# A change to a kernel

A Trainium2 kernel in Tile for eight cores. Each change is traced through the code before it is run; then its result is given, and at the end why.

## The inputs

From the reference program:

~~~python
kernel_name = 'mk_sandwich_d1_jaxref_r4_da7661'
~~~

The reference program's inputs, by name, type and shape, before any split over the cores:

~~~text
L0_attn_x: bfloat16 [2, 4096, 256]
L0_attn_ln1_w: bfloat16 [256]
L0_attn_ln1_b: bfloat16 [256]
L0_attn_Wqk: bfloat16 [64, 256]
L0_attn_bqk: bfloat16 [64]
L0_attn_Wv: bfloat16 [512, 256]
L0_attn_bv: bfloat16 [512]
L0_attn_Wg: bfloat16 [512, 256]
L0_attn_bg: bfloat16 [512]
L0_attn_Wo: bfloat16 [256, 512]
L0_attn_bo: bfloat16 [256]
L0_attn_ln2_w: bfloat16 [256]
L0_attn_ln2_b: bfloat16 [256]
L0_attn_gamma: bfloat16 [4, 64]
L0_attn_beta: bfloat16 [4, 64]
L0_attn_pos_emb: bfloat16 [65]
L0_ffn_wg: bfloat16 [32, 256]
L0_ffn_w1: bfloat16 [32, 256, 256]
L0_ffn_w2: bfloat16 [32, 256, 256]
L0_ffn_w3: bfloat16 [32, 256, 256]
L0_ffn_sw1: bfloat16 [256, 256]
L0_ffn_sw2: bfloat16 [256, 256]
L0_ffn_sw3: bfloat16 [256, 256]
~~~

## The kernel

This version passes the check below.

~~~python
import numpy as np
import ml_dtypes
import concourse.bass as bass
import concourse.tile as tile
from concourse import mybir
from concourse.libnrt import PhysicalAddress, get_dma_mask_from_physical, logical_to_physical_core_id
BF = mybir.dt.bfloat16
F16 = mybir.dt.float16
I32 = mybir.dt.int32
U32 = mybir.dt.uint32
F32 = mybir.dt.float32
ACT = mybir.ActivationFunctionType
OP = mybir.AluOpType
AX = mybir.AxisListType
EPS = 1e-5
ALL = [list(range(8))]
CAP = 1280.0
PARTS = [(0, 2), (2, 8)]
BS = [64, 128]
NOV = [15, 23]
UNC = [5, 12]
NST = [32 * b // 128 for b in BS]
NSB = [NST[p] + NOV[p] for p in range(2)]
def input_shard_spec():
    return {"L0_attn_x": ("core_a", ("core_b", "hbm"), None)}
def _consts():
    bf = ml_dtypes.bfloat16
    half = 32
    pos = np.arange(4096, dtype=np.float32)
    inv = (np.float32(10000.0) ** (-np.arange(half, dtype=np.float32) / np.float32(half))).astype(np.float32)
    ang = (pos[None, :] * inv[:, None]).astype(np.float32)
    s, c = np.sin(ang), np.cos(ang)
    cs = np.concatenate([c, c, -s, s], 0)
    i64 = np.eye(64, dtype=np.float32)
    j2 = np.block([[i64, i64], [i64, i64]])
    tri = (np.arange(128)[:, None] < np.arange(128)[None, :]).astype(np.float32)
    oh = np.zeros((65, 128), np.float32)
    for k in range(127):
        oh[min(abs(k - 63), 32), k] = 1.0
    fl = np.zeros((64, 128), np.float32)
    for j in range(128):
        fl[63 - (j % 64), j] = 1.0
    mask = np.full((128, 128), -1e30, np.float32)
    mask[:64, :64] = 0
    mask[64:, 64:] = 0
    fl2 = np.zeros((128, 128), np.float32)
    fl2[:64] = fl
    oh2 = np.zeros((128, 128), np.float32)
    oh2[:65] = oh
    cb = np.concatenate([np.eye(128, dtype=np.float32), j2, tri, fl2, oh2], 1)
    er = np.arange(32, dtype=np.float32)
    sb = [np.tile(np.concatenate([er * b + 1, 32 * b - b - er * b])[None], (128, 1)) for b in BS]
    cf = np.concatenate([np.arange(128, dtype=np.float32)[:, None], mask] + sb, 1)
    nt = PARTS[1][1] - PARTS[1][0]
    rid = ((np.arange(nt)[None, :, None] * 128 + np.arange(128)[:, None, None]) * 4 + np.arange(4)[None, None, :]).astype(np.int32)
    zr = np.zeros((128, 258), np.float16)
    zr[:, 256:258] = np.full((128, 1), 1 << 24, np.int32).view(np.float16)
    return dict(
        cs=cs.astype(bf), cb=cb.astype(bf), cf=cf, rid=rid.reshape(128, nt * 4), zr=zr.view(np.int32),
        lt=(np.arange(8)[None, :] < np.arange(8)[:, None]).astype(np.float32),
    )
def kernel(tc, ins, outs):
    nc = tc.nc
    out = outs[0]
    I = {k.replace("L0_", ""): v for k, v in ins.items()}
    V, S, G, T, Y = nc.vector, nc.scalar, nc.gpsimd, nc.tensor, nc.sync
    con = {k: nc.inline_tensor(v, name="c_" + k) for k, v in _consts().items()}
    from contextlib import ExitStack
    with ExitStack() as es:
        es.enter_context(nc.allow_low_precision(reason="16-bit kernel"))
        es.enter_context(nc.allow_non_contiguous_dma(reason="small vectors"))
        cp = es.enter_context(tc.sbuf_pool(name="cp", bufs=1))
        wk = es.enter_context(tc.sbuf_pool(name="wk", bufs=2))
        ps = es.enter_context(tc.psum_pool(name="ps", bufs=2))
        pm = es.enter_context(tc.psum_pool(name="pm", bufs=5))
        turn = [0, 0]
        def PA():
            turn[0] += 1
            return ps.tile([128, 512], F32, name="pa") if turn[0] % 3 == 0 else pm.tile([128, 512], F32, name="b")
        def PT(dt):
            turn[1] += 1
            if turn[1] % 2:
                return ps.tile([128, 4, 128], dt, name="pt", bufs=1)
            return pm.tile([128, 8, 128], dt, name="b")[:, 0:4]
        aps = es.enter_context(ExitStack())
        ap = aps.enter_context(tc.sbuf_pool(name="ap", bufs=1))
        wns = es.enter_context(ExitStack())
        wnp = wns.enter_context(tc.sbuf_pool(name="wnp", bufs=1))
        def ct(name, shape, dt=BF):
            return cp.tile(shape, dt, name=name)
        def at_(name, shape, dt=BF):
            return ap.tile(shape, dt, name=name)
        def wn_(name, shape, dt=BF):
            return wnp.tile(shape, dt, name=name)
        order = tc.manual_schedule(engines={mybir.EngineType.SP})
        order.__enter__()
        xs = ct("xs", [128, 8, 256])
        xv = I["attn_x"].rearrange("b (t p) d -> p (b t) d", p=128)
        Y.dma_start(out=xs[:, 0:4], in_=xv[:, 0:4])
        S.dma_start(out=xs[:, 4:8], in_=xv[:, 4:8])
        cb = ct("cb", [128, 640])
        Y.dma_start(out=cb[:], in_=con["cb"][:, :])
        ident, j2, tri = cb[:, 0:128], cb[:, 128:256], cb[:, 256:384]
        fl, oh = cb[0:64, 384:512], cb[0:65, 512:640]
        ra = wn_("ra", [8, 128])
        rb = wn_("rb", [9, 128])
        wqk = wn_("wqk", [64, 256])
        G.dma_start(out=wqk[:], in_=I["attn_Wqk"][:, :])
        Y.dma_start(out=ra[0:2], in_=I["attn_ln1_w"].rearrange("(c p) -> c p", p=128))
        Y.dma_start(out=ra[2:4], in_=I["attn_ln1_b"].rearrange("(c p) -> c p", p=128))
        Y.dma_start(out=ra[4:8], in_=I["attn_bg"].rearrange("(c p) -> c p", p=128))
        G.dma_start(out=rb[0:1, 0:64], in_=I["attn_bqk"].rearrange("(o d) -> o d", o=1))
        G.dma_start(out=rb[1:5, 0:64], in_=I["attn_gamma"][:, :])
        G.dma_start(out=rb[5:9, 0:64], in_=I["attn_beta"][:, :])
        wvn = wn_("wvn", [128, 4, 256])
        Y.dma_start(out=wvn[:], in_=I["attn_Wv"].rearrange("(c p) d -> p c d", p=128))
        pid_y = Y.partition_id()
        cs = at_("cs", [128, 1024])
        Y.dma_start(out=cs[:], in_=con["cs"][:, bass.ds((pid_y % 4) * 1024, 1024)])
        wgn = wn_("wgn", [128, 4, 256])
        G.dma_start(out=wgn[:], in_=I["attn_Wg"].rearrange("(c p) d -> p c d", p=128))
        rows = ct("rows", [1, 768])
        G.dma_start(out=rows[:, 0:512], in_=I["attn_bv"].rearrange("(o d) -> o d", o=1))
        pe = wn_("pe", [65, 1])
        Y.dma_start(out=pe[:], in_=I["attn_pos_emb"].rearrange("(p o) -> p o", o=1))
        cf = ct("cf", [128, 257], F32)
        Y.dma_start(out=cf[:], in_=con["cf"][:, :])
        iota, maskt = cf[:, 0:1], cf[:, 1:129]
        base1 = [cf[:, 129:161], cf[:, 193:225]]
        dbase = [cf[:, 161:193], cf[:, 225:257]]
        won = wn_("won", [128, 2, 512])
        G.dma_start(out=won[:], in_=I["attn_Wo"].rearrange("(c p) d -> p c d", p=128))
        wrn = wn_("wrn", [32, 256])
        Y.dma_start(out=wrn[:], in_=I["ffn_wg"][:, :])
        Y.dma_start(out=rows[:, 512:768], in_=I["attn_bo"].rearrange("(o d) -> o d", o=1))
        w2b = ct("w2b", [128, 2, 256])
        G.dma_start(out=w2b[:, 0], in_=I["attn_ln2_w"].rearrange("(o d) -> o d", o=1).broadcast_to([128, 256]))
        G.dma_start(out=w2b[:, 1], in_=I["attn_ln2_b"].rearrange("(o d) -> o d", o=1).broadcast_to([128, 256]))
        ltm = ct("ltm", [128, 8], F32)
        Y.dma_start(out=ltm[:], in_=con["lt"][bass.ds(pid_y, 1), :].broadcast_to([128, 8]))
        nt1 = PARTS[1][1] - PARTS[1][0]
        rid = ct("rid", [128, nt1 * 4], I32)
        Y.dma_start(out=rid[:], in_=con["rid"][:, :])
        zr = ct("zr", [128, 129], I32)
        G.dma_start(out=zr[:], in_=con["zr"][:, :])
        sw13 = ct("sw13", [128, 2, 512])
        sw2 = ct("sw2", [128, 2, 256])
        Y.dma_start(out=sw13[:, :, 0:256], in_=I["ffn_sw1"].rearrange("(c p) h -> p c h", p=128))
        Y.dma_start(out=sw13[:, :, 256:512], in_=I["ffn_sw3"].rearrange("(c p) h -> p c h", p=128))
        Y.dma_start(out=sw2[:], in_=I["ffn_sw2"].rearrange("(c p) h -> p c h", p=128))
        WD = [256, 258]
        xed = [nc.dram_tensor("xe%d" % p, [NSB[p] * 128, WD[p]], F16) for p in range(2)]
        flg = ct("flg", [128, 2], F32)
        flgi = ct("flgi", [1, 2], I32)
        y0d = nc.dram_tensor("y0d", [NSB[0] * 128, 256], BF)
        y1d = nc.dram_tensor("y1d", [nt1 * 512, 256], BF)
        zrh = zr[:].bitcast(F16)
        w13 = ct("w13", [128, 32, 2, 512])
        w2a = ct("w2a", [128, 32, 2, 256])
        def zero(p):
            for r0 in range(0, NSB[p], 4):
                m = min(4, NSB[p] - r0)
                Y.dma_start(out=xed[p][r0 * 128:(r0 + m) * 128, :].rearrange("(a b) d -> a b d", a=128), in_=zrh[:, 0:WD[p]].unsqueeze(1).broadcast_to([128, m, WD[p]]))
        def wload(e0, e1):
            for e in range(e0, e1):
                for nm, dst in (("w1", w13[:, e, :, 0:256]), ("w3", w13[:, e, :, 256:512]), ("w2", w2a[:, e])):
                    Y.dma_start(out=dst, in_=I["ffn_" + nm].rearrange("e (c p) h -> p e c h", p=128)[:, e])
        ones1 = ct("ones1", [1, 128])
        V.memset(ones1[:], 1.0)
        ones = ct("ones", [128, 128])
        V.memset(ones[:], 1.0)
        MAGIC = 8388608.0
        neg32 = ct("neg32", [128, 32], F32)
        V.memset(neg32[:], -MAGIC)
        nbx = ct("nbx", [128, 4, 33], F32)
        V.memset(nbx[:], MAGIC)
        epc = ct("epc", [128, 2], F32)
        V.memset(epc[:, 0:1], EPS)
        V.memset(epc[:, 1:2], EPS * EPS)
        id16 = ct("id16", [128, 128], F16)
        V.tensor_copy(id16[:], ident)
        def rsqrt(dst, src, n, eps_col=0, scale=1.0):
            t = wk.tile([128, 8], F32, name="rs", bufs=4)
            S.activation(t[:, 0:n], src, ACT.Sqrt, bias=epc[:, eps_col:eps_col + 1], scale=scale)
            V.reciprocal(dst, t[:, 0:n])
        def apart(key, inst):
            tc.declare_no_dep(inst.ins, group=key, reason="rows of one scatter group are distinct") if key in grouped else None
            grouped.add(key)
            tc.add_to_no_dep_group(key, inst.ins)
        grouped = set()
        dum = ct("dum", [128, 1], F32)
        def sqrt_table(after):
            S.activation(dum[:], after, ACT.Sqrt, scale=0.0, bias=epc[:, 0:1])
        def stats(src, dst):
            st = wk.tile([128, 6], F32, name="st", bufs=4)
            V.bn_stats(out=st[:], in_=src)
            V.bn_aggr(out=dst, in_=st[:])
        sqrt_table(epc[:, 0:1])
        wz = ct("wz", [128, 512])
        G.memset(wz[:], 0.0)
        for _ in range(3):
            pw = PA()
            for _ in range(4):
                T.matmul(pw[:], lhsT=wz[:, 0:128], rhs=wz[:], start=True, stop=True)
        V.tensor_copy(rb[:, 64:96], rb[:, 32:64])
        V.tensor_copy(rb[:, 96:128], rb[:, 0:32])
        svf = ct("svf", [128, 24], F32)
        pt = PT(BF)
        T.transpose(pt[:, 0, 0:8], ra[:], ident[0:8, 0:8])
        T.transpose(pt[:, 1, 0:9], rb[:], ident[0:9, 0:9])
        V.tensor_copy(svf[:, 0:8], pt[:, 0, 0:8])
        V.tensor_copy(svf[:, 8:17], pt[:, 1, 0:9])
        xn = ct("xn", [128, 8, 256], F16)
        hT = at_("hT", [128, 2, 1024], F16)
        mv = ct("mv", [128, 8, 2], F32)
        r1 = ct("r1", [128, 8], F32)
        for h in range(2):
            for t in range(h * 4, h * 4 + 4):
                stats(xs[:, t], mv[:, t])
            rsqrt(r1[:, h * 4:h * 4 + 4], mv[:, h * 4:h * 4 + 4, 1], 4, 1, 1.0 + EPS)
            for t in range(h * 4, h * 4 + 4):
                V.tensor_scalar(out=xn[:, t], in0=xs[:, t], scalar1=mv[:, t, 0:1], scalar2=r1[:, t:t + 1], op0=OP.subtract, op1=OP.mult)
            for c in range(2):
                pt = PT(F16)
                for j in range(4):
                    T.transpose(pt[:, j], xn[:, h * 4 + j, c * 128:(c + 1) * 128], id16[:])
                V.tensor_scalar(out=hT[:, c, h * 512:(h + 1) * 512], in0=pt.rearrange("p a b -> p (a b)"), scalar1=svf[:, c:c + 1], scalar2=svf[:, 2 + c:3 + c], op0=OP.mult, op1=OP.add)
        S.activation(dum[:], r1[:, 7:8], ACT.Silu, scale=0.0)
        def transpose_to(dst_fn, src_fn, n, npart=128):
            for b0 in range(0, n, 4):
                m = min(4, n - b0)
                pt = PT(BF)
                for j in range(m):
                    T.transpose(pt[:, j, 0:npart], src_fn(b0 + j), ident[0:npart, 0:npart])
                dst_fn(b0, m, pt)
        wqkT = at_("wqkT", [128, 2, 128])
        def qk_evac(b, m, pt):
            V.tensor_copy(wqkT[:, :, 0:64], pt[:, 0:2, 0:64])
            V.tensor_copy(wqkT[:, :, 64:96], pt[:, 0:2, 32:64])
            V.tensor_copy(wqkT[:, :, 96:128], pt[:, 0:2, 0:32])
        transpose_to(qk_evac, lambda j: wqk[:, j * 128:(j + 1) * 128], 2, npart=64)
        wvT = at_("wvT", [128, 2, 512])
        wgT = at_("wgT", [128, 2, 512])
        for nat, dst in ((wvn, wvT), (wgn, wgT)):
            transpose_to(lambda b, m, pt, dst=dst: S.copy(dst[:, b // 4].rearrange("p (c q) -> p c q", c=4), pt),
                         lambda j, nat=nat: nat[:, j % 4, (j // 4) * 128:(j // 4 + 1) * 128], 8)
        woT = at_("woT", [128, 4, 256])
        transpose_to(lambda b, m, pt: S.copy(woT[:, b // 2:b // 2 + 2].rearrange("p e (c q) -> p e c q", c=2), pt.rearrange("p (e c) q -> p e c q", c=2)),
                     lambda j: won[:, j % 2, (j // 2) * 128:(j // 2 + 1) * 128], 8)
        wrT = ct("wrT", [128, 2, 32])
        transpose_to(lambda b, m, pt: V.tensor_copy(wrT[:], pt[:, 0:2, 0:32]), lambda j: wrn[:, j * 128:(j + 1) * 128], 2, npart=32)
        dsc = nc.dram_tensor("posrow", [1, 128], BF)
        pr = PA()
        T.matmul(pr[0:1, 0:128], lhsT=pe[:], rhs=oh, start=True, stop=True)
        prow = at_("prow", [1, 128])
        V.tensor_copy(prow[:], pr[0:1, 0:128])
        G.dma_start(out=dsc[:, :], in_=prow[:])
        hank = at_("hank", [64, 128])
        for h in range(2):
            G.dma_start(out=hank[:, h * 64:(h + 1) * 64], in_=bass.AP(tensor=dsc, offset=0, ap=[[1, 64], [1, 64]]))
        zero(0)
        wload(0, 8)
        zero(1)
        wload(8, 32)
        wns.close()
        ap2 = aps.enter_context(tc.sbuf_pool(name="ap2", bufs=1))
        def ap2_(name, shape, dt=BF):
            return ap2.tile(shape, dt, name=name)
        qk2 = at_("qk2", [128, 1024], F16)
        for h in range(2):
            pq = PA()
            for c in range(2):
                T.matmul(pq[:], lhsT=wqkT[:, c], rhs=hT[:, c, h * 512:(h + 1) * 512], start=c == 0, stop=c == 1)
            S.activation(qk2[:, h * 512:(h + 1) * 512], pq[:], ACT.Silu, bias=svf[:, 8:9])
        hd = {}
        for i in (3, 2, 0, 1):
            t = at_("hd%d" % i, [128, 1024], F16)
            tmp = t
            V.tensor_scalar(out=tmp[:], in0=qk2[:], scalar1=svf[:, 9 + i:10 + i], scalar2=svf[:, 13 + i:14 + i], op0=OP.mult, op1=OP.add)
            V.tensor_tensor(out=t[:], in0=tmp[:], in1=cs[:], op=OP.mult)
            hd[i] = t
        vt = ap2_("vt", [128, 8, 512], F16)
        for t in range(8):
            pv = PA()
            for c in range(2):
                T.matmul(pv[:], lhsT=hT[:, c, t * 128:(t + 1) * 128], rhs=wvT[:, c], start=c == 0, stop=False)
            T.matmul(pv[:], lhsT=ones1[:], rhs=rows[:, 0:512], start=False, stop=True)
            S.activation(vt[:, t], pv[:], ACT.Silu)
        lk = at_("lk", [128, 8, 64], F16)
        pl = PA()
        for t in range(8):
            T.matmul(pl[:, t * 64:(t + 1) * 64], lhsT=hd[3][:, t * 128:(t + 1) * 128], rhs=j2[:, 0:64], start=True, stop=True)
        V.tensor_copy(lk[:].rearrange("p a b -> p (a b)"), pl[:])
        pk = PA()
        for t in range(8):
            T.matmul(pk[0:64], lhsT=lk[:, t], rhs=vt[:, t], start=t == 0, stop=t == 7)
        kvm = at_("kvm", [64, 512], F16)
        V.tensor_scalar(out=kvm[:], in0=pk[0:64], scalar1=1.0 / 4096, scalar2=None, op0=OP.mult)
        kva = ap2_("kva", [64, 8, 512], F16)
        with tc.collective(replica_groups=ALL, shared_outs=[kva[:]], sems=1) as cc:
            inc = cc.remote_dma_broadcast_einops(kva[:], kvm[:], remote_sem=cc.sems[0], repeat="R p f -> S p R f")
            cc.wait_inc(cc.sems[0], inc, acquire=[kva[:]])
        pb = PA()
        T.matmul(pb[:, 0:128], lhsT=fl, rhs=hank[:], start=True, stop=True)
        biasT = at_("biasT", [128, 128], F32)
        V.tensor_tensor(out=biasT[:], in0=pb[:, 0:128], in1=maskt, op=OP.add)
        kk2 = at_("kk2", [128, 1024], F16)
        at = at_("at", [128, 8, 128])
        for h in range(2):
            pkk = PA()
            T.matmul(pkk[:], lhsT=j2, rhs=hd[2][:, h * 512:(h + 1) * 512], start=True, stop=True)
            V.tensor_copy(kk2[:, h * 512:(h + 1) * 512], pkk[:])
        for h in range(2):
            psc = PA()
            for j in range(4):
                t = h * 4 + j
                T.matmul(psc[:, j * 128:(j + 1) * 128], lhsT=kk2[:, t * 128:(t + 1) * 128], rhs=hd[0][:, t * 128:(t + 1) * 128], start=True, stop=True)
            sc = at_("sc%d" % h, [128, 4, 128], F32)
            V.scalar_tensor_tensor(out=sc[:], in0=psc[:].rearrange("p (a b) -> p a b", a=4), scalar=1.0 / 64, in1=biasT[:].unsqueeze(1).broadcast_to([128, 4, 128]), op0=OP.mult, op1=OP.add)
            V.scalar_tensor_tensor(out=at[:, h * 4:h * 4 + 4], in0=sc[:], scalar=0.0, in1=sc[:], op0=OP.max, op1=OP.mult)
        gT = ap2_("gT", [128, 4, 1024], F16)
        for ec in range(4):
            for h in range(2):
                pg = PA()
                for c in range(2):
                    T.matmul(pg[:], lhsT=wgT[:, c, ec * 128:(ec + 1) * 128], rhs=hT[:, c, h * 512:(h + 1) * 512], start=c == 0, stop=c == 1)
                S.activation(gT[:, ec, h * 512:(h + 1) * 512], pg[:], ACT.Silu, bias=svf[:, 4 + ec:5 + ec])
        pks = PA()
        b4 = (T.partition_id() // 4) * 4
        for r in range(4):
            T.matmul(pks[:], lhsT=j2[0:64, :], rhs=kva[:, bass.ds(b4 + r, 1), :].rearrange("p a b -> p (a b)"), start=r == 0, stop=r == 3)
        kvs = at_("kvs", [128, 512], F16)
        V.tensor_copy(kvs[:], pks[:])
        pdT = gT[:].bitcast(BF)
        mvs = ct("mvs", [128, 3, 8, 2], F32)
        rr = ct("rr", [128, 3, 8], F32)
        nm = ct("nm", [128, 3, 8], F32)
        lg = ct("lg", [128, 8, 32], F32)
        ml = ct("ml", [128, 8, 32], F32)
        mk = ct("mk", [128, 8, 32])
        posS = ct("posS", [128, 8, 32], F32)
        sl = ct("sl", [128, 8, 32], F32)
        s8 = ct("s8", [128, 8, 8], F32)
        t8 = ct("t8", [128, 8, 8], F32)
        ix = ct("ix", [128, 8, 4], U32)
        cntp = ct("cntp", [128, 2, 32], F32)
        er = []
        MAGIC = 8388608.0
        def negmr(dst, m, r):
            V.scalar_tensor_tensor(out=dst, in0=m, scalar=-1.0, in1=r, op0=OP.mult, op1=OP.mult)
        x1 = xs[:].bitcast(F16)
        xfT = xn[:].rearrange("p t d -> p (t d)").rearrange("p (c q) -> p c q", c=2)
        xfa = ct("xfa", [128, 2, 256], F16)
        xq1 = ct("xq1", [128, 2, 4, 258], F16)
        xqb = []
        xqs = lambda t: xq1[:, t - 2] if t < 4 else xqb[0][:, t - 4]
        xw = lambda t: xfa[:, t] if t < 2 else xqs(t)[:, 0, 0:256]
        G.tensor_copy(xq1[:, :, :, 256:258].bitcast(I32).rearrange("p t k o -> p (t k o)"), rid[:, 0:8])
        pas = {}
        def attend(h):
            for ec in range(4):
                po = PA() if h == 0 else pm.tile([128, 512], F32, name="b")
                T.matmul(po[:], lhsT=kvs[:, ec * 128:(ec + 1) * 128], rhs=hd[1][:, h * 512:(h + 1) * 512], start=True, stop=False)
                for j in range(4):
                    t = h * 4 + j
                    T.matmul(po[:, j * 128:(j + 1) * 128], lhsT=vt[:, t, ec * 128:(ec + 1) * 128], rhs=at[:, t], start=False, stop=j == 3)
                V.tensor_tensor(out=pdT[:, ec, h * 512:(h + 1) * 512], in0=po[:], in1=gT[:, ec, h * 512:(h + 1) * 512], op=OP.mult)
        def outproj(h):
            pr = ps.tile([128, 512], F32, name="pa") if h < 2 else pm.tile([128, 512], F32, name="b")
            pr = pr[:].rearrange("p (j d) -> p j d", j=2)
            for j in range(2):
                t = h * 2 + j
                for ec in range(4):
                    T.matmul(pr[:, j], lhsT=pdT[:, ec, t * 128:(t + 1) * 128], rhs=woT[:, ec], start=ec == 0, stop=False)
                T.matmul(pr[:, j], lhsT=ones1[:], rhs=rows[:, 512:768], start=False, stop=True)
            pas[h] = pr
        def ln2(h):
            pr = pas[h]
            tl = range(h * 2, h * 2 + 2)
            H = slice(h * 2, h * 2 + 2)
            for j, t in enumerate(tl):
                stats(pr[:, j], mvs[:, 0, t])
            rsqrt(rr[:, 0, H], mvs[:, 0, H, 1], 2)
            negmr(nm[:, 0, H], mvs[:, 0, H, 0], rr[:, 0, H])
            ob = wk.tile([128, 2, 256], F16, name="ob", bufs=4)
            for j, t in enumerate(tl):
                S.activation(ob[:, j], pr[:, j], ACT.Identity, bias=nm[:, 0, t:t + 1], scale=rr[:, 0, t:t + 1])
            return ob
        first = {}
        def order_after(a, b):
            tc.add_manual_dep(a.ins, b.ins.name, mybir.DependencyInfo(mybir.DependencyClass.NoSync, mybir.DependencyReason.DATA))
        def warm(n, name):
            for _ in range(n):
                pw = pm.tile([128, 512], F32, name="b")
                tr = T.matmul(pw[:], lhsT=wz[:, 0:128], rhs=wz[:], start=True, stop=True)
                tc.keep_in_program_order(tr)
        lasts = []
        st8 = {}
        for p in range(2):
            st8[p] = dict(off=base1[p], dcur=dbase[p], cap=None, capn=None, tot=None, ebs=[])
        def chain(h):
            p = 0 if h * 2 < PARTS[0][1] else 1
            ta, tb = h * 2, h * 2 + 2
            pa0, last = PARTS[p][0], tb == PARTS[p][1]
            n = 2
            ob = first[h]
            tl = range(ta, tb)
            H = P = slice(ta, tb)
            V.tensor_tensor(out=ob[:], in0=ob[:], in1=w2b[:, 0].unsqueeze(1).broadcast_to([128, 2, 256]), op=OP.mult)
            V.tensor_tensor(out=ob[:], in0=ob[:], in1=w2b[:, 1].unsqueeze(1).broadcast_to([128, 2, 256]), op=OP.add)
            for j, t in enumerate(tl):
                stats(ob[:, j], mvs[:, 1, t])
            rsqrt(rr[:, 1, H], mvs[:, 1, H, 1], 2)
            for j, t in enumerate(tl):
                V.scalar_tensor_tensor(out=x1[:, t], in0=ob[:, j], scalar=rr[:, 1, t:t + 1], in1=xs[:, t], op0=OP.mult, op1=OP.add)
            for j, t in enumerate(tl):
                stats(x1[:, t], mvs[:, 2, t])
            rsqrt(rr[:, 2, H], mvs[:, 2, H, 1], 2)
            negmr(nm[:, 1, H], mvs[:, 2, H, 0], rr[:, 2, H])
            for j, t in enumerate(tl):
                xwi = S.activation(xw(t), x1[:, t], ACT.Identity, bias=nm[:, 1, t:t + 1], scale=rr[:, 2, t:t + 1])
                if h == 3:
                    order_after(xwi, st_["xT"])
                if p == 1:
                    Y.dma_start(out=xqs(t)[:, 1:4, 0:256], in_=xqs(t)[:, 0:1, 0:256].broadcast_to([128, 3, 256]))
            negmr(nm[:, 2, H], mvs[:, 1, H, 0], rr[:, 1, H])
            pt = ps.tile([128, 4, 128], F16, name="pt", bufs=1)
            for c in range(2):
                for j, t in enumerate(tl):
                    tr = T.transpose(pt[:, c * 2 + j], xw(t)[:, c * 128:(c + 1) * 128], id16[:])
                    if h == 3 and c == 0 and j == 0:
                        order_after(tr, st_["mm"])
            S.copy(xfT[:, :, h * 256:(h + 1) * 256], pt[:].rearrange("p (c j) q -> p c (j q)", c=2))
            plg = ps.tile([128, n, 32], F32, name="pa")
            for t in tl:
                for c in range(2):
                    T.matmul(plg[:, t - ta], lhsT=xfT[:, c, t * 128:(t + 1) * 128], rhs=wrT[:, c], start=c == 0, stop=c == 1)
            if h == 2:
                warm(6, "a")
            gm = wk.tile([128, n, 8], F32, name="gm")
            S.copy(lg[:, P], plg[:])
            V.tensor_reduce(out=gm[:], in_=plg[:].rearrange("p t (g k) -> p t g k", k=4), axis=AX.X, op=OP.max)
            g8 = wk.tile([128, n, 8], F32, name="g8")
            for j in range(n):
                V.max(out=g8[:, j], in_=gm[:, j])
            for j in range(n):
                V.tensor_scalar(out=gm[:, j], in0=gm[:, j], scalar1=g8[:, j, 3:4], scalar2=-2e30, op0=OP.is_lt, op1=OP.mult)
            V.tensor_tensor(out=ml[:, P].rearrange("p t (g k) -> p (t g) k", k=4), in0=plg[:].rearrange("p t (g k) -> p (t g) k", k=4), in1=gm[:].rearrange("p t g -> p (t g)").unsqueeze(2).broadcast_to([128, n * 8, 4]), op=OP.add)
            for t in tl:
                V.max(out=t8[:, t], in_=ml[:, t])
            V.tensor_tensor(out=mk[:, P], in0=ml[:, P], in1=t8[:, P, 3:4].broadcast_to([128, n, 32]), op=OP.is_ge)
            pos = ps.tile([128, n + 1, 32], F32, name="pa")
            for u in range(pa0, tb):
                T.matmul(pos[:, n], lhsT=ones[:], rhs=mk[:, u], start=u == pa0, stop=u == tb - 1)
            for t in tl:
                for u in range(pa0, t):
                    T.matmul(pos[:, t - ta], lhsT=ones[:], rhs=mk[:, u], start=u == pa0, stop=False)
                T.matmul(pos[:, t - ta], lhsT=tri, rhs=mk[:, t], start=t == pa0, stop=True)
            if h == 2:
                warm(2, "b")
            a = st8[p]
            nb = wk.tile([128, 4, 32], F32, name="nb", bufs=3)
            if a["cap"] is None:
                V.tensor_scalar(out=nb[:, 0], in0=pos[:, n], scalar1=1.0 / 128, scalar2=0.5 - 0.5 / 128 - BS[p] / 128.0, op0=OP.mult, op1=OP.add)
            else:
                V.scalar_tensor_tensor(out=nb[:, 0], in0=pos[:, n], scalar=1.0 / 128, in1=a["capn"][:], op0=OP.mult, op1=OP.subtract)
            V.tensor_scalar(out=nbx[:, h, 1:33], in0=nb[:, 0], scalar1=MAGIC, scalar2=MAGIC, op0=OP.add, op1=OP.max)
            tot = 0.0 if a["tot"] is None else a["tot"]
            V.tensor_tensor_scan(out=nb[:, 3], data0=nbx[:, h, 0:32], data1=neg32[:], initial=tot, op0=OP.add, op1=OP.add)
            V.scalar_tensor_tensor(out=nb[:, 3], in0=nb[:, 3], scalar=128.0, in1=a["dcur"], op0=OP.mult, op1=OP.add)
            V.tensor_tensor(out=sl[:, P], in0=pos[:, 0:n], in1=a["off"].unsqueeze(1).broadcast_to([128, n, 32]), op=OP.add)
            dl = wk.tile([128, n, 32], F32, name="dl")
            nd = nb[:, 3].unsqueeze(1).broadcast_to([128, n, 32])
            if a["cap"] is None:
                V.scalar_tensor_tensor(out=dl[:], in0=pos[:, 0:n], scalar=float(BS[p]), in1=nd, op0=OP.is_ge, op1=OP.mult)
            else:
                V.tensor_tensor(out=dl[:], in0=pos[:, 0:n], in1=a["cap"][:].unsqueeze(1).broadcast_to([128, n, 32]), op=OP.is_ge)
                V.tensor_tensor(out=dl[:], in0=dl[:], in1=nd, op=OP.mult)
            V.tensor_tensor(out=sl[:, P], in0=sl[:, P], in1=dl[:], op=OP.add)
            V.tensor_tensor(out=sl[:, P], in0=sl[:, P], in1=mk[:, P], op=OP.mult)
            for t in tl:
                V.max(out=s8[:, t], in_=sl[:, t])
            V.tensor_scalar(out=ix[:, P], in0=s8[:, P, 0:4], scalar1=-1.0, scalar2=None, op0=OP.add)
            for k in range(4):
                for t in tl:
                    with tc.issue_after(lasts[0]) if lasts else ExitStack():
                        inst = G.indirect_dma_start(out=xed[p][:, :], out_offset=bass.IndirectOffsetOnAxis(ap=ix[:, t, k:k + 1], axis=0), in_=xw(t) if p == 0 else xqs(t)[:, k], in_offset=None)
                    lasts[:] = [inst.ins]
                    apart("xe%d" % p, inst)
            V.tensor_tensor_scan(out=nb[:, 2], data0=nbx[:, h, 1:33], data1=neg32[:], initial=tot, op0=OP.add, op1=OP.add)
            S.copy(posS[:, P], pos[:, 0:n])
            eb = ct("eb%d" % h, [128, 1], F32)
            V.tensor_scalar(out=nb[:, 0], in0=nb[:, 2], scalar1=iota, scalar2=None, op0=OP.is_le, op1=OP.add, accum_out=eb[:])
            a["ebs"].append(eb)
            if not last:
                q = ct("st%d" % h, [128, 6, 32], F32)
                V.tensor_scalar(out=nb[:, 1], in0=nbx[:, h, 1:33], scalar1=-MAGIC, scalar2=None, op0=OP.add)
                V.scalar_tensor_tensor(out=q[:, 0], in0=nb[:, 1], scalar=0.0, in1=nb[:, 3], op0=OP.is_gt, op1=OP.mult)
                V.tensor_tensor(out=q[:, 1], in0=q[:, 0], in1=a["off"], op=OP.add)
                if a["cap"] is None:
                    V.tensor_scalar(out=q[:, 2], in0=nb[:, 1], scalar1=128.0, scalar2=float(BS[p]), op0=OP.mult, op1=OP.add)
                else:
                    V.scalar_tensor_tensor(out=q[:, 2], in0=nb[:, 1], scalar=128.0, in1=a["cap"][:], op0=OP.mult, op1=OP.add)
                V.tensor_scalar(out=q[:, 3], in0=q[:, 2], scalar1=1.0 / 128, scalar2=-0.5 + 0.5 / 128, op0=OP.mult, op1=OP.add)
                V.tensor_tensor(out=q[:, 4], in0=q[:, 1], in1=q[:, 2], op=OP.add)
                V.tensor_scalar(out=q[:, 4], in0=q[:, 4], scalar1=-1.0, scalar2=32.0 * BS[p] + 1, op0=OP.mult, op1=OP.add)
                V.tensor_copy(q[:, 5, 0:1], nb[:, 2, 31:32])
                a.update(off=q[:, 1], cap=q[:, 2], capn=q[:, 3], dcur=q[:, 4], tot=q[:, 5, 0:1])
            else:
                S.copy(cntp[:, p], pos[:, n])
                for e2 in a["ebs"][:-1]:
                    V.tensor_tensor(out=eb[:], in0=eb[:], in1=e2[:], op=OP.add)
                over = ct("over%d" % p, [128, 4], F32)
                for i in range(1, len(a["ebs"])):
                    V.tensor_scalar(out=over[:, i:i + 1], in0=eb[:], scalar1=32.0 * i, scalar2=-32.0, op0=OP.is_ge, op1=OP.mult)
                for i in range(1, len(a["ebs"])):
                    V.tensor_tensor(out=eb[:], in0=eb[:], in1=over[:, i:i + 1], op=OP.add)
                V.tensor_scalar(out=eb[:], in0=eb[:], scalar1=31.0, scalar2=None, op0=OP.min)
                dg = wk.tile([128, 128], BF, name="dg")
                V.tensor_scalar(out=dg[:], in0=ident, scalar1=eb[:], scalar2=None, op0=OP.mult)
                pe_ = ps.tile([128, 512], F32, name="pa")
                T.matmul(pe_[:, 0:128], lhsT=ones[:], rhs=dg[:], start=True, stop=True)
                e_i = ct("e_i%d" % p, [1, 128], I32)
                V.tensor_copy(e_i[:], pe_[0:1, 0:128])
                er.append(e_i)
                V.tensor_scalar(out=flg[:, p:p + 1], in0=nb[:, 2, 31:32], scalar1=float(-UNC[p]), scalar2=0.0, op0=OP.add, op1=OP.max)
        sqrt_table(gT[:, 3, 1023:1024])
        attend(0)
        outproj(0)
        outproj(1)
        first[0] = ln2(0)
        first[1] = ln2(1)
        chain(0)
        attend(1)
        outproj(2)
        outproj(3)
        aps.close()
        mo = es.enter_context(tc.sbuf_pool(name="mo", bufs=1))
        fo = mo.tile([128, 8, 256], BF, name="fo")
        mv5 = mo.tile([128, 8, 2], F32, name="mv5")
        r5 = mo.tile([128, 3, 8], F32, name="r5")
        shT = mo.tile([128, 8, 2, 128], BF, name="shT")
        xbs = es.enter_context(ExitStack())
        xqp = xbs.enter_context(tc.sbuf_pool(name="xqp", bufs=1))
        xbp = xbs.enter_context(tc.sbuf_pool(name="xbp", bufs=4))
        xqb.append(xqp.tile([128, 4, 4, 258], F16, name="xq"))
        G.tensor_copy(xqb[0][:, :, :, 256:258].bitcast(I32).rearrange("p t k o -> p (t k o)"), rid[:, 8:24])
        first[2] = ln2(2)
        first[3] = ln2(3)
        chain(1)
        pin = tc.keep_in_program_order
        pcs, fus, ygs = {}, {}, {}
        dwv = xqb[0][:].rearrange("p t k o -> p (t k o)")[:, 0:4096].rearrange("p (t k q) -> p t k q", t=8, k=4)
        dws = lambda t: dwv[:, t]
        yga = xq1[:].bitcast(BF).rearrange("p t k o -> p (t k o)")[:, 0:2048].rearrange("p (t k q) -> p t k q", t=2, k=4)
        wfl = w13[:].rearrange("p e c h -> p (e c h)")
        ev = wfl[:, 0:14336].rearrange("p (t r d) -> p t r d", t=8, r=7)
        ygb = wfl[:, 16384:16384 + 8192].rearrange("p (t k d) -> p t k d", t=8, k=4)
        for t in range(8):
            ygs[t] = yga[:, t] if t < PARTS[0][1] else ygb[:, t]
        y0r = y0d.rearrange("(s q) d -> q s d", q=128)
        def diag(t, dw):
            for k in range(4):
                V.tensor_scalar(out=dw[:, k], in0=ident, scalar1=cl["w4"][:, t, k:k + 1], scalar2=None, op0=OP.mult)
            return dw
        def fetch(t):
            for k in range(4):
                G.indirect_dma_start(out=ygs[t][:, k], out_offset=None, in_=y0d[:, :], in_offset=bass.IndirectOffsetOnAxis(ap=ix[:, t, k:k + 1], axis=0))
        def combine_sum(t):
            pcs[t] = pm.tile([128, 512], F32, name="b")[:, 0:256]
            for hc in range(2):
                T.matmul(pcs[t][:], lhsT=shT[:, t, hc], rhs=sw2[:, hc], start=hc == 0, stop=False)
            for k in range(4):
                T.matmul(pcs[t][:], lhsT=dws(t)[:, k], rhs=ygs[t][:, k], start=False, stop=k == 3)
        def combine_stats(t):
            st = wk.tile([128, 6], F32, name="st", bufs=4)
            pin(V.bn_stats(out=st[:], in_=pcs[t][:]))
            pin(V.bn_aggr(out=mv5[:, t], in_=st[:]))
            pin(S.activation(r5[:, 2, t:t + 1], mv5[:, t, 1:2], ACT.Sqrt, bias=epc[:, 0:1]))
        def combine_norm(t):
            pin(V.reciprocal(r5[:, 0, t:t + 1], r5[:, 2, t:t + 1]))
            pin(V.scalar_tensor_tensor(out=r5[:, 1, t:t + 1], in0=mv5[:, t, 0:1], scalar=-1.0, in1=r5[:, 0, t:t + 1], op0=OP.mult, op1=OP.mult))
            fus[t] = wk.tile([128, 256], F32, name="fu")
            pin(S.activation(fus[t][:], pcs[t][:], ACT.Identity, bias=r5[:, 1, t:t + 1], scale=r5[:, 0, t:t + 1]))
        def combine_out(t):
            pin(V.scalar_tensor_tensor(out=fo[:, t], in0=fus[t][:], scalar=nm[:, 2, t:t + 1], in1=x1[:, t], op0=OP.add, op1=OP.add))
        def gates():
            pp = ml
            wt = mo.tile([128, 8, 32], F32, name="wt")
            zz = ct("zz", [128, 8], F32)
            ws = ct("ws", [128, 8], F32)
            mx = ct("mx", [128, 8], F32)
            cnt = mo.tile([128, 32], F32, name="cnt")
            cna = mo.tile([128, 8, 32], F32, name="cna")
            bas = mo.tile([128, 2, 32], F32, name="bas")
            w4 = mo.tile([128, 8, 4], F32, name="w4")
            cl["w4"] = w4
            wide = lambda x: x.unsqueeze(2).broadcast_to([128, 8, 32])
            pin(V.tensor_tensor(out=cnt[:], in0=cntp[:, 0], in1=cntp[:, 1], op=OP.add))
            with tc.collective(replica_groups=ALL, shared_outs=[cna[:]], sems=1) as cc:
                inc = cc.remote_dma_broadcast_einops(cna[:], cnt[:], remote_sem=cc.sems[0], repeat="R p f -> S p R f")
                cc.wait_inc(cc.sems[0], inc, acquire=[cna[:]])
            V.tensor_reduce(out=mx[:], in_=lg[:], axis=AX.X, op=OP.max)
            V.tensor_tensor(out=lg[:], in0=lg[:], in1=wide(mx[:]), op=OP.subtract)
            yield
            S.activation(lg[:], lg[:], ACT.Tanh, scale=0.5)
            V.tensor_scalar(out=pp[:], in0=lg[:], scalar1=-1.0, scalar2=1.0, op0=OP.mult, op1=OP.add)
            yield
            yield
            for q in range(4):
                pin(V.reciprocal(pp[:, q * 2:q * 2 + 2], pp[:, q * 2:q * 2 + 2]))
                yield
            pin(V.scalar_tensor_tensor(out=pp[:], in0=lg[:], scalar=1.0, in1=pp[:], op0=OP.add, op1=OP.mult))
            V.tensor_tensor(out=wt[:], in0=pp[:], in1=mk[:], op=OP.mult)
            yield
            pin(V.tensor_reduce(out=zz[:], in_=pp[:], axis=AX.X, op=OP.add))
            yield
            pin(V.tensor_reduce(out=ws[:], in_=wt[:], axis=AX.X, op=OP.add))
            V.scalar_tensor_tensor(out=ws[:], in0=zz[:], scalar=1e-9, in1=ws[:], op0=OP.mult, op1=OP.add)
            V.reciprocal(ws[:], ws[:])
            V.tensor_tensor(out=wt[:], in0=wt[:], in1=wide(ws[:]), op=OP.mult)
            yield
            pin(V.tensor_tensor(out=cna[:], in0=cna[:], in1=wide(ltm[:]), op=OP.mult))
            yield
            pin(V.tensor_reduce(out=bas[:, 0], in_=cna[:].rearrange("p r e -> p e r"), axis=AX.X, op=OP.add))
            V.tensor_tensor(out=bas[:, 1], in0=bas[:, 0], in1=cntp[:, 0], op=OP.add)
            for p, (ta, tb) in enumerate(PARTS):
                V.tensor_tensor(out=posS[:, ta:tb], in0=posS[:, ta:tb], in1=bas[:, p:p + 1].broadcast_to([128, tb - ta, 32]), op=OP.add)
            yield
            yield
            pin(V.tensor_scalar(out=posS[:], in0=posS[:], scalar1=CAP, scalar2=None, op0=OP.is_lt))
            V.tensor_tensor(out=wt[:], in0=wt[:], in1=posS[:], op=OP.mult)
            yield
            eqs = []
            for q in range(5):
                if q < 4:
                    P = slice(q * 2, q * 2 + 2)
                    eq = wk.tile([128, 2, 4, 32], F32, name="eq")
                    pin(V.tensor_tensor(out=eq[:], in0=sl[:, P].unsqueeze(2).broadcast_to([128, 2, 4, 32]), in1=s8[:, P, 0:4].unsqueeze(3).broadcast_to([128, 2, 4, 32]), op=OP.is_equal))
                    pin(V.tensor_tensor(out=eq[:], in0=eq[:], in1=wt[:, P].unsqueeze(2).broadcast_to([128, 2, 4, 32]), op=OP.mult))
                    eqs.append(eq)
                if q:
                    pin(V.tensor_reduce(out=w4[:, q * 2 - 2:q * 2], in_=eqs[q - 1][:], axis=AX.X, op=OP.add))
                yield
        st_ = {}
        def load(p, s0, s1):
            m = s1 - s0
            xb = xbp.tile([128, 4, WD[p]], F16, name="xb%d" % p, bufs=6 if p == 0 else 5)
            Y.dma_start(out=xb[:, 0:m], in_=xed[p].rearrange("(s q) d -> q s d", q=128)[:, s0:s1])
            regs = [None] * m
            if s0 >= NST[p]:
                o = s0 - NST[p]
                _, regs = nc.values_load_multi_w_load_instructions(er[p][0:1, o:o + m], engines=[mybir.EngineType.PE], min_val=0, max_val=31, skip_runtime_bounds_check_because="clamped to 0..31")
            yb = xbp.tile([128, 4, 256], BF, name="yb", bufs=5)
            for j in range(m):
                st_[(p, s0 + j)] = dict(xb=xb, j=j, rv=regs[j], yb=yb, last=j == m - 1)
        def gate_mul(ph, dst):
            sg = wk.tile([128, 256], BF, name="sg", bufs=3)
            S.activation(sg[:], ph[:, 0:256], ACT.Silu)
            V.tensor_tensor(out=dst, in0=ph[:, 256:512], in1=sg[:], op=OP.mult)
        def stage_x(u):
            k, p, s, ld = u
            if k == "S":
                return
            d = st_[(p, s)]
            pt = pm.tile([128, 8, 128], F16, name="b")
            for c in range(2):
                T.transpose(pt[:, c], d["xb"][:, d["j"], c * 128:(c + 1) * 128], id16[:])
            d["xT"] = wk.tile([128, 2, 128], F16, name="xT", bufs=3)
            st_["xT"] = (V.tensor_copy if k == "O" else S.copy)(d["xT"][:], pt[:, 0:2])
        def stage_1(u):
            k, p, s, ld = u
            ph = pm.tile([128, 512], F32, name="b")
            if k == "O":
                d = st_[(p, s)]
                for c in range(2):
                    T.matmul(ph[:], lhsT=d["xT"][:, c], rhs=w13[:, bass.ds(d["rv"], 1), c].rearrange("p a b -> p (a b)"), start=c == 0, stop=c == 1)
            else:
                if k == "S":
                    jobs = [(lambda c, q: sw13[:, c, q * 128:(q + 1) * 128], lambda c: xfT[:, c, s * 128:(s + 1) * 128], slice(0, 128))]
                else:
                    d = st_[(p, s)]
                    w = 64 if k == "P" else 128
                    ex = [2 * s, 2 * s + 1] if k == "P" else [s]
                    jobs = [(lambda c, q, e=e: w13[:, e, c, q * 128:(q + 1) * 128], lambda c, i=i: d["xT"][:, c, i * w:(i + 1) * w], slice(i * w, (i + 1) * w)) for i, e in enumerate(ex)]
                phv = ph[:].rearrange("p (q s) -> p q s", q=4)
                for wf, xf_, sl_ in jobs:
                    for q in range(4):
                        for c in range(2):
                            st_["mm"] = T.matmul(phv[:, q, sl_], lhsT=wf(c, q), rhs=xf_(c), start=c == 0, stop=c == 1)
            if k == "S":
                gate_mul(ph, shT[:, s].rearrange("p a b -> p (a b)"))
            else:
                d["hh"] = wk.tile([128, 256], BF, name="hh", bufs=3)
                gate_mul(ph, d["hh"][:])
                d["hT"] = d["hh"]
        def stage_2(u):
            k, p, s, ld = u
            if k != "O":
                return
            d = st_[(p, s)]
            pth = pm.tile([128, 8, 128], BF, name="b")
            for hc in range(2):
                T.transpose(pth[:, hc], d["hh"][:, hc * 128:(hc + 1) * 128], ident)
            hT_ = wk.tile([128, 256], BF, name="hT_", bufs=3)
            V.tensor_copy(hT_[:], pth[:, 0:2].rearrange("p a b -> p (a b)"))
            d["hT"] = hT_
        def stage_3(u):
            k, p, s, ld = u
            if k == "S":
                return
            d = st_[(p, s)]
            j = d["j"]
            py = ps.tile([128, 512], F32, name="pa") if p else pm.tile([128, 512], F32, name="b")
            ex = [2 * s, 2 * s + 1] if k == "P" else [s]
            for i, e in enumerate(ex):
                for hc in range(2):
                    w2_ = w2a[:, bass.ds(d["rv"], 1), hc].rearrange("p a b -> p (a b)") if k == "O" else w2a[:, e, hc]
                    T.matmul(py[:, i * 256:(i + 1) * 256], lhsT=d["hT"][:, hc * 128:(hc + 1) * 128], rhs=w2_, start=hc == 0, stop=hc == 1)
            if k == "P":
                S.copy(d["yb"][0:64, j], py[0:64, 0:256])
                V.tensor_copy(d["yb"][64:128, j], py[64:128, 256:512])
            else:
                S.copy(d["yb"][:, j], py[:, 0:256])
            if p == 1:
                apart("y1", G.indirect_dma_start(out=y1d[:, :], out_offset=bass.IndirectOffsetOnAxis(ap=d["xb"][:, j, 256:258].bitcast(U32), axis=0), in_=d["yb"][:, j], in_offset=None, bounds_check=nt1 * 512 - 1, oob_is_err=False))
            elif d["last"]:
                Y.dma_start(out=y0r[:, s - j:s + 1], in_=d["yb"][:, 0:j + 1])
        def run(units, hook=None, lead=None):
            n = len(units)
            st_["mm"] = None
            if lead is None:
                lead = range(n)
            for i in range(n + 3):
                for u, i0 in zip(units, lead):
                    if i0 == i and u[3]:
                        load(u[1], u[2], u[3])
                if i < n:
                    stage_x(units[i])
                if 1 <= i < n + 1:
                    stage_1(units[i - 1])
                if 2 <= i < n + 2:
                    (stage_2 if units[i - 2][0] == "O" else stage_3)(units[i - 2])
                if 3 <= i < n + 3 and units[i - 3][0] == "O":
                    stage_3(units[i - 3])
                if hook:
                    hook(i)
        def blocks(p, kind, lo, hi):
            return [(kind, p, s, min(s + 4, hi) if (s - lo) % 4 == 0 else 0) for s in range(lo, hi)]
        sh = [("S", 0, t, 0) for t in range(8)]
        ub = blocks(1, "E", 0, NST[1])
        ua = blocks(0, "O", NST[0], NST[0] + UNC[0])
        units = blocks(0, "P", 0, NST[0]) + ua + ub
        na = units.index(ub[1])
        rest = blocks(1, "O", NST[1], NST[1] + UNC[1])
        at0 = units.index(ub[11])
        rest = units[at0:] + rest
        units = units[:at0]
        for i, u in enumerate(rest):
            units.append(u)
            if i % 3 == 2 and sh:
                units.append(sh.pop(0))
        cl = {}
        gen = gates()
        GE = 43
        def hook(i):
            if i == 2:
                chain(3)
            if i >= 18:
                next(gen, None)
            if i == na + 3:
                for t in range(*PARTS[0]):
                    fetch(t)
            for t in range(8):
                if i - GE - 2 * t in (0, 1):
                    for k in range((i - GE) % 2 * 2, (i - GE) % 2 * 2 + 2):
                        pin(V.tensor_scalar(out=dws(t)[:, k], in0=ident, scalar1=cl["w4"][:, t, k:k + 1], scalar2=None, op0=OP.mult))
            if i == na + 4:
                V.tensor_tensor(out=flg[:, 0:1], in0=flg[:, 0:1], in1=flg[:, 1:2], op=OP.add)
                V.tensor_copy(flgi[:, 0:1], flg[0:1, 0:1])
        for u in units:
            if u[3] and not u[1]:
                load(0, u[2], u[3])
        chain(2)
        Y.dma_start(out=y0d[(NST[0] + UNC[0]) * 128:NSB[0] * 128, :].rearrange("(a b) d -> a b d", a=128), in_=zrh[:, 0:256].bitcast(BF).unsqueeze(1).broadcast_to([128, NOV[0] - UNC[0], 256]))
        run(units, hook, [max(i - 6, 14) if u[1] else -1 for i, u in enumerate(units)])
        order.__exit__(None, None, None)
        def combine_all(ts):
            n = len(ts)
            for i in range(n + 2):
                if i < n:
                    combine_sum(ts[i])
                    combine_stats(ts[i])
                if 0 < i <= n:
                    combine_norm(ts[i - 1])
                if i > 1:
                    combine_out(ts[i - 2])
        for _ in gen:
            pass
        combine_all(range(*PARTS[0]))
        fv = nc.values_load(flgi[0:1, 0:1], min_val=0, max_val=64, skip_runtime_bounds_check_because="a count of blocks")
        with tc.If(fv > 0):
            run(blocks(0, "O", NST[0] + UNC[0], NSB[0]) + blocks(1, "O", NST[1] + UNC[1], NSB[1]))
            for t in range(*PARTS[0]):
                fetch(t)
            combine_all(range(*PARTS[0]))
        ta, tb = PARTS[1]
        ov = out.rearrange("b (r t p) d -> p (b r) t d", p=128, t=8)
        for t in range(ta, tb):
            Y.dma_start(out=ygs[t], in_=y1d[(t - ta) * 512:(t - ta + 1) * 512, :].rearrange("(q k) d -> q k d", k=4))
        combine_all(range(ta, tb))
        with tc.collective(replica_groups=ALL, shared_outs=[ev], sems=8) as cc:
            for arm in tc.SwitchCoreId([mybir.EngineType.Pool, mybir.EngineType.SP]):
                home = arm.logical - arm.logical % 8
                phys = [logical_to_physical_core_id(home + r, arm.node_id_4) for r in range(8)]
                r = arm.logical % 8
                dst = PhysicalAddress.from_phys(phys[0], node_id=arm.node_id_4)
                if r == 0:
                    cc.wait_entry_barrier(synchronizes=[ev])
                    total = sum(bin(get_dma_mask_from_physical(phys[q], phys[0])).count("1") for q in range(1, 8))
                    for own, t in [(1, 0), (1, 1), (0, 0), (0, 1), (1, 2), (1, 3), (1, 4), (0, 2), (1, 5), (0, 3), (1, 6), (0, 4), (1, 7), (0, 5), (0, 6), (0, 7)]:
                        if own:
                            Y.dma_start(out=ov[:, 0, t], in_=fo[:, t])
                        else:
                            cc.wait_inc(cc.sems[t], total, acquire=[ev[:, t]])
                            Y.dma_start(out=ov[:, 1:8, t], in_=ev[:, t])
                else:
                    for t in range(8):
                        cc.remote_dma(ev[:, t, r - 1], fo[:, t], remote_sem=cc.sems[t], pid=dst.pnc, routing_id=dst.rid,
                                      dma_engine_mask=get_dma_mask_from_physical(phys[r], phys[0]))
~~~

## The check

Each version is built for the chip and then run in the instruction-level simulator with its race detector on. The run must end, and the outputs must be finite and agree with the reference within bounds. A version can fail by a data race, a semaphore race, a deadlock, NaN or inf, wrong values, a read of memory that it has not written, or a refusal by the build. The simulator fills memory that was never written with NaN and refuses most reads of bytes that still belong to an earlier tile. Tile gives a tile its slot at its first write; tiles of one tag take their slots in the order in which the code first writes them, while other ready work may be reordered; a deadlock over slots is found when the kernel is built.

## Change 1, to the kernel above

~~~diff
--- before.py
+++ after.py
@@ -18,7 +18,7 @@
 PARTS = [(0, 2), (2, 8)]
 BS = [64, 128]
 NOV = [15, 23]
-UNC = [5, 12]
+UNC = [1, 2]
 NST = [32 * b // 128 for b in BS]
 NSB = [NST[p] + NOV[p] for p in range(2)]
 def input_shard_spec():
~~~

### Trace

1. One hunk: `UNC = [5, 12]` becomes `[1, 2]`. It is used in the range of the `y0d` zero fill, in `flg[:, p]` through `float(-UNC[p])`, in the unit lists `ua` and `rest`, and in the ranges inside `tc.If(fv > 0)`. The lengths of these lists also set `na`, `at0` and the trip count of `run`, which time the hook. No tile shape changes: `NST = [16, 32]` and `NSB = [31, 55]` stay.

2. Zero fill of `y0d`. Rows run from (16 + 1) * 128 = 2176 to 31 * 128 = 3968, which is 1792 rows, or 14 per partition when a = 128. The source broadcast is `NOV[0] - UNC[0]` = 14. The shapes agree. The one unconditional block, s = 16, is stored by `y0r[:, s - j:s + 1]`, so rows 0 to 2175 are also covered.

3. Does the threshold still match the blocks run? `flg` is max(total - UNC, 0), and the If runs blocks 17..30 and 34..54. Overflow above 1 or 2 blocks sets `fv` above 0, so the remainder is processed and `fetch` plus `combine_all(range(*PARTS[0]))` are redone. Consistent; the branch is merely taken more readily.

4. Positions. `units` starts as 16 P, then `ua` = one O (index 16), then 32 E from index 17. `na` = index of `ub[1]` = 18, and `at0` = index of `ub[11]` = 28. The `fetch` now falls at i = 21. The O unit at index 16 runs `stage_3` at i = 19, so its store is traced before the fetch and Tile sees the read after write on `y0d`. At i = 22 the two `flg` columns are added. Column 1 comes from `chain(3)` at i = 2, column 0 from `chain(0)`. Both precede it.

5. Loads. The upfront loop loads p = 0 only: four P groups and one O group, five `xb0` tiles against bufs 6. Block 16 reads `er[0]`, written by `chain(0)`. Blocks 32 and 33 of p = 1 read `er[1]`, and their lead is at least 14, after i = 2. Closed.

6. The `rest` loop. `rest = units[at0:] + rest` is now 21 E units (s = 11..31) plus `blocks(1, "O", 32, 34)`, two units: length 23, where the old length was 21 + 12 = 33. The shared-expert units enter only by `if i % 3 == 2 and sh: units.append(sh.pop(0))`. With i from 0 to 22 the hits are 2, 5, 8, 11, 14, 17 and 20: seven pops, of S units t = 0..6. The next hit would be i = 23, past the end. With length 33 there were eleven hits, so all eight popped. Now `("S", 0, 7, 0)` remains in `sh`.

7. Is unit S 7 run anywhere else? `sh` has no later use. The If's `run` takes only O blocks. The sole writer of `shT` is `gate_mul(ph, shT[:, s]...)` in `stage_1` for kind "S". Therefore `shT[:, 7]` has no writer.

8. Is it read? `combine_all(range(ta, tb))` with PARTS[1] = (2, 8) includes t = 7, and `combine_sum(7)` does `T.matmul(pcs[t][:], lhsT=shT[:, t, hc], ...)` for hc = 0, 1. The read is unconditional. `shT` lives in pool `mo`, opened after `aps.close()`, on space that `ap` and `ap2` gave up. In `mo` it follows `fo` (4096 bytes), `mv5` and `r5`; the `ap` tiles started there with `cs` (2048) and `hT` (4096), so more `ap` tiles held the bytes before. The 512 bytes per partition of `shT[:, 7]` are thus an earlier tile's bytes, never rewritten.

9. Do the remaining hook events still occur? There are 28 + 23 + 7 = 58 units, so i reaches 60. The diag builds for t = 7 fall at i = 43 + 14 = 57 and 58, reached. The gates generator starts at i = 18, and its nineteenth step, which finishes `w4`, is at i = 36, before 43. Closed.

10. The enlarged If: 14 + 21 = 35 O blocks, same stages and tags, in groups of at most four. Nothing printed shows a slot cycle there, and its p = 1 rows are stored before the `y1d` reads that follow.

11. Forecast: the counts and ranges hold except for the dropped S unit. On every schedule and every core the matmul for t = 7 reads `shT[:, 7]`, which no instruction wrote. The simulator should refuse that read as stale bytes before any value reaches an output.

Verdict before the run: it reads memory that it has not written, or goes out of bounds (chance of passing: 3 in 100).

### Result

The version read memory that it had not written, or went out of bounds.

~~~text
concourse.bass_interp.WorkerFailure: Worker process crashed during simulation: 1 (exit code 1), 2 (exit code 1), 3 (exit code 1), 4 (exit code 1), 5 (exit code 1), 6 (exit code 1), 7 (exit code 1), 8 (exit code 1)
Worker 1 raised RuntimeError: Attempt to read data for sbuf tensor shT_870 (id: 113) accessed memory that's potentially conflicting with
- wvT_280 (line 92, id: 53)
(The other workers' errors are in this exception's `raised`, and on stderr.)
~~~

## Trying a fix

Steps 6 to 8 found it. The tensor `shT_870` (id 113) is the `shT` whose slice 7 has no writer, and `wvT_280` (id 53) is the earlier `ap` tile still owning those bytes. The unit left in `sh` must run before `combine_sum(7)`, whatever the length of `rest`.

~~~diff
--- before.py
+++ after.py
@@ -761,4 +761,5 @@
             if i % 3 == 2 and sh:
                 units.append(sh.pop(0))
+        units += sh
         cl = {}
         gen = gates()
~~~

The list grows to 59 units, and S unit 7, at index 58, writes `shT[:, 7]` in `stage_1` at i = 59, before any `combine_all`. It has no load, and `na`, `at0` and the other leads stay. The remaining risk is the larger `tc.If` with 35 O blocks, likely entered more often and hidden so far by the first fault; its loads, stores and redone combine for t = 0 and 1 appear consistent. Chance of passing: 87 in 100.

The patched version passed the check.

The run confirms that the added line suffices under the simulator; it was not run on a chip. It does not show whether the larger `tc.If` was entered. The patch cures the fault, because unit 7 is now computed for any length of `rest`, and it keeps `UNC = [1, 2]`. It gives up placing that unit among the `rest` units: it follows the last O unit. A denser condition, such as `i % 2 == 1`, would also empty `sh` at this length, but it would still depend on the length of `rest`.

## Why change 1 failed

The rule is the check's: most reads of bytes that still belong to an earlier tile are refused. Before the change the length of `rest` protected these lines: 33 entries gave room for eleven pops where eight were needed, so `sh` always emptied. Nothing in the loop enforced it.

A chip would be harmed (not run): by the code, the matmul would add leftover `wvT` weights in place of the shared expert's hidden values for tile 7.

The trace in hindsight. The forecast was right. Step 6 decided it, and steps 7 and 8 carried it to the unwritten slice. The message adds which earlier tile it was, `wvT`, which step 8 left unnamed. Step 10 partly rested on a guess: "Nothing printed shows a slot cycle there". That the build produced a program to simulate settles it, since a slot deadlock would have been found at build, and the patched version, with the same If, passed as well.

To carry over. When a constant sets the length of a list, check every other unit interleaved by position in it: count the insertions and confirm that all units that a later stage reads are emitted.
